# Rescheduling the shared-expert matmuls around the MoE pair loop: two hidden groups ahead of it, two output tiles behind it

A Trainium2 kernel in raw Bass, reviewed for correctness before it was run.

## The reference

~~~python
import numpy as np
import jax
import jax.numpy as jnp
def _softmax(x, axis=-1):
    return jax.nn.softmax(x, axis=axis)
def _gelu(x):
    return jax.nn.gelu(x, approximate=True)
def _silu(x):
    return jax.nn.silu(x)
def _sigmoid(x):
    return jax.nn.sigmoid(x)
def _layernorm(x, axis=-1, eps=1e-05):
    m = jnp.mean(x, axis=axis, keepdims=True)
    v = jnp.var(x, axis=axis, keepdims=True)
    return (x - m) / jnp.sqrt(v + eps)
def _scatter_add(tgt, idx, src, axis=0):
    return tgt.at[idx].add(src)
def _segment_sum(src, seg, n):
    return jax.ops.segment_sum(src, seg, n)
kernel_name = 'mk_gps_d1_gnn_r8_ceea18'
def setup_inputs(seed: int=0):
    np.random.seed(seed)
    _w = jnp.asarray
    def _rec_inputs():
        import jax
        import jax.numpy as jnp
        _gk = jax.random.key(seed)
        x = -0.0002117 + 1 * jax.random.normal(jax.random.fold_in(_gk, 1), (1250, 512), jnp.float32)
        src = jax.random.randint(jax.random.fold_in(_gk, 2), (40000,), 0, 1250, jnp.int32)
        dst = jax.random.randint(jax.random.fold_in(_gk, 3), (40000,), 0, 1250, jnp.int32)
        _o = jnp.argsort(dst, stable=True)
        src = src[_o]
        dst = dst[_o]
        return (x, src, dst)
    x, src, dst = _rec_inputs()
    def _L0_gnn_setup():
        import jax, jax.numpy as jnp
        import numpy as np
        from math import sqrt
        N_NODES = 6250
        N_EDGES = 50000
        D_EMB = 512
        HEADS = 8
        DK = 32
        DV = 32
        key = jax.random.key(seed)
        ks = jax.random.split(key, 8)
        x = jax.random.normal(ks[0], (N_NODES, D_EMB), dtype=jnp.float32)
        edge_index = jax.random.randint(ks[1], (2, N_EDGES), 0, N_NODES, dtype=jnp.int64)
        def lin(k, fan_in, fan_out):
            bound = 1.0 / sqrt(fan_in)
            kw, kb = jax.random.split(k)
            W = jax.random.uniform(kw, (fan_in, fan_out), minval=-bound, maxval=bound, dtype=jnp.float32)
            b = jax.random.uniform(kb, (fan_out,), minval=-bound, maxval=bound, dtype=jnp.float32)
            return (W, b)
        Wk, bk = lin(ks[2], D_EMB, HEADS * DK)
        Wq, bq = lin(ks[3], D_EMB, HEADS * DK)
        Wv, bv = lin(ks[4], D_EMB, HEADS * DV)
        Wa, ba = lin(ks[5], HEADS * DV, D_EMB)
        Wf, bf = lin(ks[6], D_EMB, D_EMB)
        return {'x': x, 'edge_index': edge_index, 'Wk': Wk, 'bk': bk, 'Wq': Wq, 'bq': bq, 'Wv': Wv, 'bv': bv, 'Wa': Wa, 'ba': ba, 'Wf': Wf, 'bf': bf}
    _L0_gnn_all = _L0_gnn_setup()
    _L0_gnn_in = {k: v for k, v in _L0_gnn_all.items() if k in ('Wk', 'bk', 'Wq', 'bq', 'Wv', 'bv', 'Wa', 'ba', 'Wf', 'bf')}
    del _L0_gnn_all
    def _L0_mix_setup():
        import jax, jax.numpy as jnp
        import numpy as np
        D_MODEL = 512
        NUM_HEADS = 8
        HEAD_DIM = D_MODEL // NUM_HEADS
        EPS = 1e-06
        def _feature_map(t):
            return jax.nn.elu(t) + 1.0
        key = jax.random.key(seed)
        ks = jax.random.split(key, 9)
        s = 1.0 / np.sqrt(D_MODEL)
        x = jax.random.normal(ks[0], (4, 1024, D_MODEL), dtype=jnp.float32)
        Wq = jax.random.uniform(ks[1], (D_MODEL, D_MODEL), jnp.float32, -s, s)
        bq = jax.random.uniform(ks[2], (D_MODEL,), jnp.float32, -s, s)
        Wk = jax.random.uniform(ks[3], (D_MODEL, D_MODEL), jnp.float32, -s, s)
        bk = jax.random.uniform(ks[4], (D_MODEL,), jnp.float32, -s, s)
        Wv = jax.random.uniform(ks[5], (D_MODEL, D_MODEL), jnp.float32, -s, s)
        bv = jax.random.uniform(ks[6], (D_MODEL,), jnp.float32, -s, s)
        Wo = jax.random.uniform(ks[7], (D_MODEL, D_MODEL), jnp.float32, -s, s)
        bo = jax.random.uniform(ks[8], (D_MODEL,), jnp.float32, -s, s)
        return {'x': x, 'Wq': Wq, 'bq': bq, 'Wk': Wk, 'bk': bk, 'Wv': Wv, 'bv': bv, 'Wo': Wo, 'bo': bo}
    _L0_mix_all = _L0_mix_setup()
    _L0_mix_in = {k: v for k, v in _L0_mix_all.items() if k in ('Wq', 'bq', 'Wk', 'bk', 'Wv', 'bv', 'Wo', 'bo')}
    del _L0_mix_all
    def _L0_ffn_setup():
        import jax, jax.numpy as jnp
        import numpy as np
        D, E, DR, K, DFF, DSH = (512, 64, 64, 2, 256, 1024)
        TEMP = 0.7
        SHARED_SCALE = 0.25
        EPS = 1e-05
        def _ln(x, g, b):
            m = jnp.mean(x, axis=-1, keepdims=True)
            v = jnp.mean(jnp.square(x - m), axis=-1, keepdims=True)
            return (x - m) * jax.lax.rsqrt(v + EPS) * g + b
        key = jax.random.key(seed)
        ks = jax.random.split(key, 16)
        s = 0.02
        return {'x': jax.random.normal(ks[0], (1, 512, D), dtype=jnp.float32), 'ln1_g': jnp.ones((D,), jnp.float32), 'ln1_b': jnp.zeros((D,), jnp.float32), 'Wr': jax.random.normal(ks[1], (D, DR), jnp.float32) * s, 'codebook': jax.random.normal(ks[2], (E, DR), jnp.float32), 'W1': jax.random.normal(ks[3], (E, D, DFF), jnp.float32) * s, 'b1': jnp.zeros((E, DFF), jnp.float32), 'W2': jax.random.normal(ks[4], (E, DFF, D), jnp.float32) * s, 'b2': jnp.zeros((E, D), jnp.float32), 'Ws1': jax.random.normal(ks[5], (D, DSH), jnp.float32) * s, 'bs1': jnp.zeros((DSH,), jnp.float32), 'Ws2': jax.random.normal(ks[6], (DSH, D), jnp.float32) * s, 'bs2': jnp.zeros((D,), jnp.float32), 'ffln_g': jnp.ones((D,), jnp.float32), 'ffln_b': jnp.zeros((D,), jnp.float32), 'Wf1': jax.random.normal(ks[7], (D, DFF), jnp.float32) * s, 'bf1': jnp.zeros((DFF,), jnp.float32), 'Wf2': jax.random.normal(ks[8], (DFF, D), jnp.float32) * s, 'bf2': jnp.zeros((D,), jnp.float32)}
    _L0_ffn_all = _L0_ffn_setup()
    _L0_ffn_in = {k: v for k, v in _L0_ffn_all.items() if k in ('ln1_g', 'ln1_b', 'Wr', 'codebook', 'W1', 'b1', 'W2', 'b2', 'Ws1', 'bs1', 'Ws2', 'bs2', 'ffln_g', 'ffln_b', 'Wf1', 'bf1', 'Wf2', 'bf2')}
    del _L0_ffn_all
    return {'x': x, 'src': src, 'dst': dst, 'L0_gnn_Wk': _L0_gnn_in['Wk'], 'L0_gnn_bk': _L0_gnn_in['bk'], 'L0_gnn_Wq': _L0_gnn_in['Wq'], 'L0_gnn_bq': _L0_gnn_in['bq'], 'L0_gnn_Wv': _L0_gnn_in['Wv'], 'L0_gnn_bv': _L0_gnn_in['bv'], 'L0_gnn_Wa': _L0_gnn_in['Wa'], 'L0_gnn_ba': _L0_gnn_in['ba'], 'L0_gnn_Wf': _L0_gnn_in['Wf'], 'L0_gnn_bf': _L0_gnn_in['bf'], 'L0_mix_Wq': _L0_mix_in['Wq'], 'L0_mix_bq': _L0_mix_in['bq'], 'L0_mix_Wk': _L0_mix_in['Wk'], 'L0_mix_bk': _L0_mix_in['bk'], 'L0_mix_Wv': _L0_mix_in['Wv'], 'L0_mix_bv': _L0_mix_in['bv'], 'L0_mix_Wo': _L0_mix_in['Wo'], 'L0_mix_bo': _L0_mix_in['bo'], 'L0_ffn_ln1_g': _L0_ffn_in['ln1_g'], 'L0_ffn_ln1_b': _L0_ffn_in['ln1_b'], 'L0_ffn_Wr': _L0_ffn_in['Wr'], 'L0_ffn_codebook': _L0_ffn_in['codebook'], 'L0_ffn_W1': _L0_ffn_in['W1'], 'L0_ffn_b1': _L0_ffn_in['b1'], 'L0_ffn_W2': _L0_ffn_in['W2'], 'L0_ffn_b2': _L0_ffn_in['b2'], 'L0_ffn_Ws1': _L0_ffn_in['Ws1'], 'L0_ffn_bs1': _L0_ffn_in['bs1'], 'L0_ffn_Ws2': _L0_ffn_in['Ws2'], 'L0_ffn_bs2': _L0_ffn_in['bs2'], 'L0_ffn_ffln_g': _L0_ffn_in['ffln_g'], 'L0_ffn_ffln_b': _L0_ffn_in['ffln_b'], 'L0_ffn_Wf1': _L0_ffn_in['Wf1'], 'L0_ffn_bf1': _L0_ffn_in['bf1'], 'L0_ffn_Wf2': _L0_ffn_in['Wf2'], 'L0_ffn_bf2': _L0_ffn_in['bf2']}
def reference(x, src, dst, L0_gnn_Wk, L0_gnn_bk, L0_gnn_Wq, L0_gnn_bq, L0_gnn_Wv, L0_gnn_bv, L0_gnn_Wa, L0_gnn_ba, L0_gnn_Wf, L0_gnn_bf, L0_mix_Wq, L0_mix_bq, L0_mix_Wk, L0_mix_bk, L0_mix_Wv, L0_mix_bv, L0_mix_Wo, L0_mix_bo, L0_ffn_ln1_g, L0_ffn_ln1_b, L0_ffn_Wr, L0_ffn_codebook, L0_ffn_W1, L0_ffn_b1, L0_ffn_W2, L0_ffn_b2, L0_ffn_Ws1, L0_ffn_bs1, L0_ffn_Ws2, L0_ffn_bs2, L0_ffn_ffln_g, L0_ffn_ffln_b, L0_ffn_Wf1, L0_ffn_bf1, L0_ffn_Wf2, L0_ffn_bf2):
    import jax
    import jax.numpy as jnp
    def _L0_gnn_ref(x, edge_index, Wk, bk, Wq, bq, Wv, bv, Wa, ba, Wf, bf):
        import jax, jax.numpy as jnp
        import numpy as np
        from math import sqrt
        N_NODES = 6250
        N_EDGES = 50000
        D_EMB = 512
        HEADS = 8
        DK = 32
        DV = 32
        N = x.shape[0]
        receivers, senders = (edge_index[0], edge_index[1])
        K = (x @ Wk + bk).reshape(N, HEADS, DK)
        Q = (x @ Wq + bq).reshape(N, HEADS, DK)
        V = (x @ Wv + bv).reshape(N, HEADS, DV)
        att = jnp.exp(jnp.einsum('ehd,ehd->eh', Q[receivers], K[senders]) / sqrt(DK))
        denom = jax.ops.segment_sum(att, receivers, num_segments=N)
        att = att / denom[receivers]
        msg = att[:, :, None] * V[senders]
        agg = jnp.zeros((N, HEADS, DV), dtype=V.dtype).at[receivers].add(msg)
        out = jax.nn.relu(agg).reshape(N, HEADS * DV)
        out = jax.nn.relu(out @ Wa + ba)
        out = jax.nn.relu(out @ Wf + bf)
        return x + out
    def _L0_mix_ref(x, Wq, bq, Wk, bk, Wv, bv, Wo, bo):
        import jax, jax.numpy as jnp
        import numpy as np
        D_MODEL = 512
        NUM_HEADS = 8
        HEAD_DIM = D_MODEL // NUM_HEADS
        EPS = 1e-06
        def _feature_map(t):
            return jax.nn.elu(t) + 1.0
        B, N, C = x.shape
        H, D = (NUM_HEADS, HEAD_DIM)
        q = (x @ Wq.T + bq).reshape(B, N, H, D).transpose(0, 2, 1, 3)
        k = (x @ Wk.T + bk).reshape(B, N, H, D).transpose(0, 2, 1, 3)
        v = (x @ Wv.T + bv).reshape(B, N, H, D).transpose(0, 2, 1, 3)
        q = _feature_map(q)
        k = _feature_map(k)
        kv = jnp.einsum('bhnd,bhne->bhde', k, v)
        k_sum = k.sum(axis=2)
        z = jnp.einsum('bhnd,bhd->bhn', q, k_sum)[..., None] + EPS
        out = jnp.einsum('bhnd,bhde->bhne', q, kv) / z
        out = out.transpose(0, 2, 1, 3).reshape(B, N, C)
        return out @ Wo.T + bo
    def _L0_ffn_ref(x, ln1_g, ln1_b, Wr, codebook, W1, b1, W2, b2, Ws1, bs1, Ws2, bs2, ffln_g, ffln_b, Wf1, bf1, Wf2, bf2):
        import jax, jax.numpy as jnp
        import numpy as np
        D, E, DR, K, DFF, DSH = (512, 64, 64, 2, 256, 1024)
        TEMP = 0.7
        SHARED_SCALE = 0.25
        EPS = 1e-05
        def _ln(x, g, b):
            m = jnp.mean(x, axis=-1, keepdims=True)
            v = jnp.mean(jnp.square(x - m), axis=-1, keepdims=True)
            return (x - m) * jax.lax.rsqrt(v + EPS) * g + b
        B, S, _ = x.shape
        T = B * S
        h = _ln(x, ln1_g, ln1_b).reshape(T, D)
        r = h @ Wr
        logits = r @ codebook.T / TEMP
        probs = jax.nn.softmax(logits, axis=-1)
        vals, idx = jax.lax.top_k(probs, K)
        w = vals / jnp.sum(vals, axis=-1, keepdims=True)
        combine = jnp.zeros((T, E), x.dtype).at[jnp.arange(T)[:, None], idx].set(w)
        eh = jax.nn.silu(jnp.einsum('td,edf->tef', h, W1) + b1)
        eo = jnp.einsum('tef,efd->ted', eh, W2) + b2
        moe = jnp.einsum('te,ted->td', combine, eo)
        shared = (jax.nn.silu(h @ Ws1 + bs1) @ Ws2 + bs2) * SHARED_SCALE
        hmoe = (moe + shared).reshape(B, S, D)
        f = _ln(hmoe, ffln_g, ffln_b)
        f = jax.nn.silu(f @ Wf1 + bf1) @ Wf2 + bf2
        return x + hmoe + f
    edge_index = jnp.stack([src, dst])
    xn = _layernorm(x, axis=-1)
    x = x + _L0_gnn_ref(xn, edge_index, L0_gnn_Wk, L0_gnn_bk, L0_gnn_Wq, L0_gnn_bq, L0_gnn_Wv, L0_gnn_bv, L0_gnn_Wa, L0_gnn_ba, L0_gnn_Wf, L0_gnn_bf) + _L0_mix_ref(xn[None], L0_mix_Wq, L0_mix_bq, L0_mix_Wk, L0_mix_bk, L0_mix_Wv, L0_mix_bv, L0_mix_Wo, L0_mix_bo)[0]
    x = x + _L0_ffn_ref(_layernorm(x, axis=-1)[None], L0_ffn_ln1_g, L0_ffn_ln1_b, L0_ffn_Wr, L0_ffn_codebook, L0_ffn_W1, L0_ffn_b1, L0_ffn_W2, L0_ffn_b2, L0_ffn_Ws1, L0_ffn_bs1, L0_ffn_Ws2, L0_ffn_bs2, L0_ffn_ffln_g, L0_ffn_ffln_b, L0_ffn_Wf1, L0_ffn_bf1, L0_ffn_Wf2, L0_ffn_bf2)[0]
    return x
_drawn_inputs = setup_inputs
def setup_inputs(seed=0):
    import zlib
    import numpy as np
    out = dict(_drawn_inputs(seed))
    spreads = {'L0_ffn_ln1_g': (1.0, 0.2),
     'L0_ffn_ln1_b': (0.0, 0.1),
     'L0_ffn_b1': (0.0, 0.1),
     'L0_ffn_b2': (0.0, 0.1),
     'L0_ffn_bs1': (0.0, 0.1),
     'L0_ffn_bs2': (0.0, 0.1),
     'L0_ffn_ffln_g': (1.0, 0.2),
     'L0_ffn_ffln_b': (0.0, 0.1),
     'L0_ffn_bf1': (0.0, 0.1),
     'L0_ffn_bf2': (0.0, 0.1)}
    factors = {}
    for name, (base, spread) in spreads.items():
        noise = np.random.default_rng([zlib.crc32(name.encode()), seed]).standard_normal(out[name].shape)
        drawn = base * np.exp(spread * noise) if base else spread * noise
        out[name] = jnp.asarray(drawn.astype(out[name].dtype))
    for name, factor in factors.items():
        out[name] = (out[name] * factor).astype(out[name].dtype)
    return out
~~~

## The kernel before

This version passed the check below.

Parts that the change does not touch are left out, as marked.

~~~python
from contextlib import ExitStack
import numpy as np
import concourse.bass as bass
from concourse import mybir
F32 = mybir.dt.float32
F32R = mybir.dt.float32r
BF16 = mybir.dt.bfloat16
F16 = mybir.dt.float16
I32 = mybir.dt.int32
U32 = mybir.dt.uint32
ALU = mybir.AluOpType
ACT = mybir.ActivationFunctionType
AX = mybir.AxisListType
N, D, P = 1250, 512, 125
T = N // P
KD = D // 128
EDGES = 40000
EC = EDGES // P
EG = 4
GE = EC // EG
W = 20
NB = 10
WN = W * NB
SLOTS = 3
HEADS, DK = 8, 32
E, TOPK, DFF, DSH = 64, 2, 256, 1024
R = 64
PAIRS0 = E // 2
NP = 52
NB_MAX = 2 * NP
NOBODY = 1 << 20
CHUNKS = [(0, 500), (500, 500), (1000, 250)]
NQ = 1280
THIRDS = [(0, 418), (418, 416), (834, 416)]
WIDE = 418
SETS = HEADS // 2 * len(THIRDS)
TINY = 1.2e-38
COLS = {}
for _name, _n in (("mbq", 4), ("gbq", 2), ("gbk", 2), ("ba", 4), ("bs1", 8), ("bf1", 2), ("g1", 4),
                  ("b1ln", 4), ("gf", 4), ("bfln", 4)):
    COLS[_name] = (sum(n for _, n in COLS.values()), _n)
NCOLS = sum(n for _, n in COLS.values())
ROWS = {"mbk": 0, "mbv": 1, "mbo": 2, "gbf": 3, "bs2": 4, "bf2": 5, "gbv": 6}
class Turns:
    def __init__(self, *stretches):
        self.place, self.who, self.of = {}, [], []
        for ring, base, plan in stretches:
            first = len(self.who)
            for name, consumers in plan:
                for who in consumers:
                    self.place.setdefault(name, []).append(len(self.who))
                    self.who.append(who)
                    self.of.append((ring, base, first))
    def bank(self, name, i):
        g = self.place[name][i]
        ring, base, first = self.of[g]
        return base + (g - first) % ring
    def before(self, name, i):
        g = self.place[name][i]
        ring, _, first = self.of[g]
        return g - ring if g - ring >= first else None
    def filled(self, name, i):
        return self.place[name][i] + 1
    def read(self, g):
        return self.who[g], self.who[:g + 1].count(self.who[g])
    def group_read(self, name, i):
        return self.read(self.place[name][i])
TURNS = Turns((4, 0, [
    ("xnT", ["act", "dve"] * 5),
    ("mix_q", ["act"] * 12),
    ("mix_kv", ["dve"] * 20),
    ("mix_o", ["dve"] * 20),
    ("moT", ["act"] * 10),
    ("mix_wo", ["dve"] * 10),
    ("gnn_qk", ["act"] * 12),
    ("gnn_v", ["dve"] * 10),
    ("cT", ["act", "dve"] * 15),
]), (6, 0, [
    ("gnn_a", ["act"] * 12),
    ("gnn_f", ["dve"] * 10),
    ("hT", ["act", "dve"] * 5),
    ("rT", ["act"] * 3),
    ("logit", ["dve"] * 2),
    ("hidden", ["act"] * 5),
    ("rank", ["dve"] * 3),
    ("base", ["dve"]),
    ("hidden", ["act"]),
    ("combT", ["act"] * 3),
    ("hidden", ["act"]),
    ("owner", ["dve"]),
    ("hidden", ["act"]), ("shared", ["dve"] * 2), ("hidden", ["act"] * 2),
]), (2, 6, [
    ("hidden", ["act"] * 2), ("shared", ["dve"] * 2),
    ("hidden", ["act"] * 4), ("shared", ["dve"] * 2),
    ("hidden", ["act"] * 4), ("shared", ["dve"] * 4),
]), (6, 0, [
    ("fT", ["act", "dve"] * 2), ("f1", ["act"] * 2),
    ("fT", ["act", "dve"] * 2), ("f2", ["dve"] * 4), ("f1", ["act"] * 2),
    ("fT", ["act", "dve"]), ("f2", ["dve"] * 4), ("f1", ["act"] * 2),
    ("f2", ["dve"] * 2),
]))
RING = 6
def steps_before():
    after = {"mix_q": [2, 2, 1] * 4, "mix_kv": [1, 2, 1, 1, 2, 1, 2, 1, 1, 2] * 2,
             "mix_wo": [2, 1, 1, 2, 1, 1, 2, 1, 1, 2], "gnn_qk": [1] * 12, "gnn_v": [1, 0, 1, 0, 1, 0, 1, 0, 1, 1]}
    table, n = {}, 0
    for name in ("mix_q", "mix_kv", "mix_wo", "gnn_qk", "gnn_v"):
        for i, k in enumerate(after[name]):
            table[name, i] = range(n, n + k)
            n += k
    assert n == GE, n
    return table
STEPS = steps_before()
def parts_beside():
    parts = ([("hidden", i, k) for i in (10, 11) for k in range(2)] + [("shared", t, k) for t in (2, 3) for k in range(3)]
             + [("hidden", i, k) for i in range(12, 16) for k in range(2)] + [("shared", t, k) for t in (4, 5) for k in range(3)]
             + [("hidden", i, k) for i in range(16, 20) for k in range(2)] + [("shared", t, k) for t in range(6, 10) for k in range(3)])
    cost = {"hidden": 4 * 250, "shared": 3 * 512}
    total, done, table = sum(cost[p[0]] for p in parts), 0, [[] for _ in range(PAIRS0)]
    for part in parts:
        table[min(PAIRS0 - 1, done * PAIRS0 // total)].append(part)
        done += cost[part[0]]
    return table
BESIDE = parts_beside()
def at_least(eng, sem, value):
    if not isinstance(value, int) or value > 0:
        eng.wait_ge(sem, value)
def block_kernel(nc, A, out):
    ctx = ExitStack()
    with ctx:
        KB = 1024
        base = nc.sbuf_base + (-nc.sbuf_base) % 64
        def at(name, shape, dt, offset):
            return nc.alloc_sbuf_tensor_at(name, shape, dt, offset=base + int(offset))
        def sem(name):
            return ctx.enter_context(nc.semaphore(name))
        fixed = [0]
        def keep(name, shape, dt):
            size = int(np.prod(shape[1:])) * mybir.dt.size(dt)
            off = fixed[0]
            fixed[0] += size + (-size) % 64
            return at(name, shape, dt, off)
        ident = keep("ident", [128, 128], F32)
        cols = keep("cols", [128, NCOLS], F32)
        b1R = at("b1R", [1, 4, DFF], F32, fixed[0])
        rows = keep("rows", [128, len(ROWS), D], F32)
        XR = keep("XR", [P, T, D], F32)
        st = keep("st", [P, T, 6], F32)
        mv = keep("mv", [P, T, 2], F32)
        rs = keep("rs", [P, T], F32)
        nb = keep("nb", [P, T], F32)
        r1 = keep("r1", [P, T], F32)
        rr = keep("rr", [P, T, 2], F32)
        eps2 = keep("eps2", [P, 1], F32)
        eps = keep("eps", [P, 1], F32)
        Wr_s = keep("Wr_s", [128, KD, E], F32)
        cbT_s = keep("cbT_s", [E, E], F32)
        b2_s = keep("b2_s", [E, D], F32)
        spare = keep("spare", [1, 1], F32)
        tiny = keep("tiny", [128, 1], F32)
        counted = keep("counted", [1, 2], F32)
        wtop = keep("wtop", [P, T, TOPK], F32)
        idxg = keep("idxg", [128, 2, 1], U32)
        idxs = keep("idxs", [128, 2, 1], U32)
        lst = keep("lst", [128, NP + 4], U32)
        gat = keep("gat", [128, NP + 4], U32)
        owner = keep("owner", [1, NB_MAX], I32)
        last = keep("last", [1, 1], I32)
        carry = keep("carry", [1, 4, 1], F32)
        one_row = keep("one_row", [1, R], F32)
        levels = keep("levels", [1, 1], I32)
        place_f = keep("place_f", [1, GE], F32)
        place = keep("place", [1, GE], I32)
        gm = keep("gm", [P, 2, GE], F32)
        fixed[0] += (-fixed[0]) % 64
        G = fixed[0]
# ... lines 177 to 184 left out
        V = ph("V", [P, T, HEADS // 2, 3, DK], F32, 80)
# ... lines 186 to 210 left out
        C = ph("C", [P, T, NQ], F32, 20)
# ... lines 212 to 223 left out
        HM = ph("HM", [P, T, D], F32, 20)
# ... lines 225 to 269 left out
        ps = ctx.enter_context(nc.psum_tensor("ps", [128, 8 * 512], F32))
# ... lines 271 to 280 left out
        qk_d = nc.dram_tensor("qk_d", [2, 2, 2 * 128, N], F32, kind="Internal").ap()
        z_d = nc.dram_tensor("z_d", [N, D], F32, kind="Internal").ap()
        y_d = nc.dram_tensor("y_d", [N * TOPK, D], F32, kind="Internal").ap()
        list_d = nc.dram_tensor("list_d", [128 * NP, 1], U32, kind="Internal").ap()
# ... lines 285 to 335 left out
        PARTS = [(0, 112), (112, P)]
        @blk.sync
        def _(sp):
# ... lines 339 to 399 left out
            H = sp.value_load(last[0:1, 0:1], min_val=PAIRS0 // 2 - 1, max_val=NP // 2 - 1)
# ... lines 401 to 419 left out
        def _(gp):
# ... lines 421 to 513 left out
            H = gp.value_load(last[0:1, 0:1], min_val=PAIRS0 // 2 - 1, max_val=NP // 2 - 1)
# ... lines 515 to 533 left out
        def _(v):
            V_ = nc.vector
# ... lines 536 to 708 left out
            L = v.value_load(levels[0:1, 0:1], min_val=1, max_val=N // W + 1)
# ... lines 710 to 853 left out
            v.drain()
            V_.tensor_single_scalar(posw[:, 1, :], posw[:, 0, :], 127, ALU.bitwise_and)
            V_.tensor_single_scalar(posw[:, 2, :], posw[:, 0, :], 7, ALU.logical_shift_right)
            v.drain()
            V_.scalar_tensor_tensor(posi[:, :, :].rearrange("p k t -> p (k t)"), posw[:, 1, :], float(NP), posw[:, 2, :], ALU.mult, ALU.add)
            v.drain().then_inc(pos_made, 1)
            reads("owner", 0)
            V_.tensor_scalar(owner[:, :], bank(TURNS.bank("owner", 0), NB_MAX, 1), float(E - 1), None, ALU.min).then_inc(dve_read, 1)
            V_.tensor_scalar(last_i[:, :], base_s[0:1, E:E + 1], 1.0 / R, -1.0, ALU.mult, ALU.add)
            v.drain()
            V_.tensor_single_scalar(last[:, :], last_i[:, :], 2, ALU.logical_shift_right)
            v.drain().then_inc(owner_made, 1)
            def shared_sum(t):
                reads("shared", t)
                V_.scalar_tensor_tensor(HM[:, t, :], bank(TURNS.bank("shared", t), D, P), 0.25, row("bs2"), ALU.mult, ALU.add).then_inc(dve_read, 1)
            def rows_turned(p, u):
                v.wait_ge(tr_done, p + 1)
                at_least(v, h_done, p - 1)
                for k in range(KD):
                    i = V_.tensor_scalar(hgT[:, u, k, :], bank(u, 128, 128, k * 128), col("g1", k), col("b1ln", k), ALU.mult, ALU.add)
                i.then_inc(tr_read, 1)
            def hidden_turned(p, u):
                v.wait_ge(x_done, p + 1)
                at_least(v, e_done, p - 1)
                V_.tensor_copy(ehT[:, u, :, :], bank(3, DFF, 128, DFF * u).rearrange("p (m n) -> p m n", m=2)).then_inc(x_read, 1)
            for t in range(2):
                shared_sum(t)
            v.wait_ge(lst_in, 16)
            V_.tensor_single_scalar(gat[:, :], lst[:, :], 1, ALU.logical_shift_right)
            v.drain().then_inc(gat_made, 1)
            rows_turned(0, 0)
            for p in range(PAIRS0):
                rows_turned(p + 1, (p + 1) % 2)
                hidden_turned(p, p % 2)
                for name, t, part in BESIDE[p]:
                    if name == "shared" and part == 2:
                        shared_sum(t)
            H = v.value_load(last[0:1, 0:1], min_val=PAIRS0 // 2 - 1, max_val=NP // 2 - 1)
            with v.If(H > PAIRS0 // 2 - 1):
                with v.Fori(PAIRS0 // 2 - 1, H) as h:
                    for u in range(2):
                        rows_turned(2 * h + u + 3, 1 - u)
                        hidden_turned(2 * h + u + 2, u)
            def f_read(t):
                reads("fT", t)
                for k in range(KD):
                    i = V_.tensor_scalar(fT[:, k, t * P:t * P + P], bank(TURNS.bank("fT", t), P, 128, k * P),
                                         col("gf", k), col("bfln", k), ALU.mult, ALU.add)
                i.then_inc(dve_read, 1)
            def output(t):
                reads("f2", t)
                if t >= 2:
                    v.wait_ge(out_sent[t % 2], 16 * len(PARTS) * (t // 2))
                V_.tensor_tensor(outS[:, t % 2, :], bank(TURNS.bank("f2", t), D, P), XR[:, t, :], ALU.add).then_inc(dve_read, 1)
                v.drain().then_inc(out_made, 1)
            v.wait_ge(xy_kept, 2 * T)
            for t in range(T + 3):
                if t < T:
                    v.wait_ge(yt_in[t % 2], 16 * len(PARTS) * (t // 2 + 1))
                    V_.scalar_tensor_tensor(HM[:, t, :], Yt[:, t % 2, 0, :], wtop[:, t, 0:1], HM[:, t, :], ALU.mult, ALU.add)
                    v.drain()
                    V_.scalar_tensor_tensor(HM[:, t, :], Yt[:, t % 2, 1, :], wtop[:, t, 1:2], HM[:, t, :], ALU.mult, ALU.add)
                    v.drain().then_inc(yt_used, 1)
                    spread(HM[:, t, :], mv, t, f_var)
                if 1 <= t <= T:
                    if t >= 3:
                        v.wait_ge(filled, TURNS.filled("fT", t - 3))
                    norm_tile(fz[:, (t - 1) % 2, :], HM[:, t - 1, :], mv, t - 1, f_std).then_inc(fz_made, 1)
                    V_.tensor_tensor(XR[:, t - 1, :], XR[:, t - 1, :], HM[:, t - 1, :], ALU.add)
                if t >= 3 and t % 2:
                    f_read(t - 2)
                if t == T:
                    for i in range(4):
                        output(i)
            for i in range(4, T):
                output(i)
        @blk.scalar
        def _(a):
            S_ = nc.scalar
            def reads(name, i):
                a.wait_ge(filled, TURNS.filled(name, i))
            for j, w in enumerate(("src", "dst")):
                for p0, p1 in PARTS:
                    a.dma_start(e_i[p0:p1, j, :], A[w][p0:p1, :]).then_inc(edges_in, 16)
            a.dma_start(cols[:, :], A["cols"]).then_inc(cols_in, 16)
            def x_std(i):
                a.wait_ge(ln_var, i + 1)
                S_.activation(rs[:, 2 * i:2 * i + 2].unsqueeze(2), mv[:, 2 * i:2 * i + 2, 1:2], ACT.Sqrt, bias=eps[:, :]).then_inc(ln_std, 1)
            def xnT_read(t):
                reads("xnT", t)
                S_.copy(xnT[:, :, t * P:t * P + P], bank(TURNS.bank("xnT", t), 4 * P).rearrange("p (k n) -> p k n", k=4)).then_inc(act_read, 1)
            def x_norm(i):
                a.wait_ge(rs_made, i + 1)
                t = 2 * i
                S_.activation(xn[:, t, :], xs[:, t, :], ACT.Identity, bias=nb[:, t:t + 1], scale=rs[:, t:t + 1]).then_inc(xn_made[0], 1)
            a.wait_ge(consts, 1)
            S_.activation(spare[:, :], eps[0:1, :], ACT.Sqrt, bias=eps[0:1, :])
            x_std(0)
            for i in range(1, 5):
                x_std(i)
                x_norm(i - 1)
                if i >= 2:
                    xnT_read(2 * i - 4)
            x_norm(4)
            xnT_read(6)
            xnT_read(8)
            for t in range(T):
                S_.activation(XR[:, t, :], xs[:, t, :], ACT.Identity, bias=nb[:, t:t + 1], scale=r1[:, t:t + 1]).then_inc(xr_set, 1)
            a.wait_ge(cols_in, 16)
            for m in range(KD):
                for c, (o, n) in enumerate(CHUNKS):
                    i = 3 * m + c
                    reads("mix_q", i)
                    if i >= 2:
                        a.wait_ge(qT_made, i - 1)
# ... lines 969 to 998 left out
                if i:
                    a.wait_ge(head_kept, i)
                S_.activation(rden[:, 0:w], sums_of(i, 0, 128, w), ACT.Identity, bias=tiny[:, :]).then_inc(den_kept, 1)
            for n in range(SETS * T):
                i, s, pair, o, w = set_of(n)
                a.wait_ge(s_made, n + 1)
                b = scores_of(n, w)
                S_.activation(b, b, ACT.Exp, scale=float(DK) ** -0.5).then_inc(s_exp, 1)
                if s == 1 and i >= 1:
                    keep_den(i - 1)
            keep_den(SETS - 1)
            for m in range(KD):
                for c, (o, n) in enumerate(CHUNKS):
                    i = 3 * m + c
                    reads("gnn_a", i)
                    S_.activation(h1T[:, m, o:o + n], bank(TURNS.bank("gnn_a", i), n), ACT.Relu, bias=col("ba", m)).then_inc(act_read, 1)
            def std_tile(mvt, t, var, done):
                a.wait_ge(var, t + 1)
                S_.activation(rs[:, t:t + 1], mvt[:, t, 1:2], ACT.Sqrt, bias=eps[:, :]).then_inc(done, 1)
            def both_stds(t):
                a.wait_ge(y_var, t + 1)
                S_.activation(rr[:, t, 0:1], mv[:, t, 1:2], ACT.Sqrt, bias=eps[:, :])
                S_.activation(rr[:, t, 1:2], mv[:, t, 1:2], ACT.Sqrt, bias=eps2[:, :], scale=1.0 + 1e-5).then_inc(y_std, 1)
            def keep_sum(t):
                a.wait_ge(z_made, t + 1)
                S_.activation(XR[:, t, :], XR[:, t, :], ACT.Identity, bias=nb[:, t:t + 1], scale=r1[:, t:t + 1]).then_inc(xy_kept, 1)
            for t in range(T):
                both_stds(t)
                if t:
                    keep_sum(t - 1)
            keep_sum(T - 1)
            for t in range(0, T, 2):
                reads("hT", t)
                for k in range(KD):
                    i = S_.activation(hT[:, k, t * P:t * P + P], bank(TURNS.bank("hT", t), P, 128, k * P), ACT.Identity,
                                      bias=col("b1ln", k), scale=col("g1", k))
                i.then_inc(act_read, 1)
            for c, (o, n) in enumerate(CHUNKS):
                reads("rT", c)
                S_.copy(rTs[:, o:o + n], bank(TURNS.bank("rT", c), n, E)).then_inc(act_read, 1)
            a.wait_ge(lmax_made, 1)
            for t in range(T):
                S_.activation(prob[:, t, :], prob[:, t, :], ACT.Exp, bias=sm[:, 0, t:t + 1], accum_out=sm[:, 1, t:t + 1]).then_inc(prob_exp, 1)
            def shared_hidden(i):
                c, g = divmod(i, 4)
                if c >= 2 and g == 0:
                    a.wait_ge(filled, TURNS.filled("shared", 2 * c - 3))
                reads("hidden", i)
                for k in range(2):
                    j = S_.activation(hsT[:, c % 2, 2 * g + k, :], bank(TURNS.bank("hidden", i), 250, 128, 250 * k), ACT.Silu, bias=col("bs1", 2 * g + k))
                j.then_inc(act_read, 1)
            a.wait_ge(z_out, 16 * T)
            for i in range(6):
                shared_hidden(i)
            for c, tiles in enumerate(((0, 4), (4, 4), (8, 2))):
                reads("combT", c)
                S_.copy(combT[:, tiles[0] * P:(tiles[0] + tiles[1]) * P], bank(TURNS.bank("combT", c), tiles[1] * P, E)).then_inc(act_read, 1)
            for i in range(6, 10):
                shared_hidden(i)
            def hidden(p, u):
                a.wait_ge(h_done, p + 1)
                at_least(a, x_done, p - 1)
                S_.activation(eh[:, u, :], bank(2, DFF, 128, DFF * u), ACT.Silu).then_inc(h_read, 1)
            def result(p, g, u):
                a.wait_ge(e_done, p + 1)
                at_least(a, y_out[u], 16 * g)
                S_.copy(eo[:, u, :], bank(4 + u, D)).then_inc(e_read, 1)
            for p in range(PAIRS0):
                hidden(p, p % 2)
                if p:
                    result(p - 1, (p - 1) // 2, (p - 1) % 2)
                for name, i, part in BESIDE[p]:
                    if name == "hidden" and part == 1:
                        shared_hidden(i)
            H = a.value_load(last[0:1, 0:1], min_val=PAIRS0 // 2 - 1, max_val=NP // 2 - 1)
            with a.If(H > PAIRS0 // 2 - 1):
                with a.Fori(PAIRS0 // 2 - 1, H) as h:
                    hidden(2 * h + 2, 0)
                    result(2 * h + 1, h, 1)
                    hidden(2 * h + 3, 1)
                    result(2 * h + 2, h + 1, 0)
            result(2 * H + 1, H, 1)
            def f_read(t):
                reads("fT", t)
                for k in range(KD):
                    i = S_.activation(fT[:, k, t * P:t * P + P], bank(TURNS.bank("fT", t), P, 128, k * P), ACT.Identity,
                                      bias=col("bfln", k), scale=col("gf", k))
                i.then_inc(act_read, 1)
            def f1_read(c):
                o, n = CHUNKS[c]
                for m in range(2):
                    i = 2 * c + m
                    reads("f1", i)
                    S_.activation(f1T[:, m, o:o + n], bank(TURNS.bank("f1", i), n), ACT.Silu, bias=col("bf1", m)).then_inc(act_read, 1)
            for t in range(T):
                std_tile(mv, t, f_var, f_std)
                if t >= 2 and t % 2 == 0:
                    f_read(t - 2)
                if t == 5:
                    f1_read(0)
            f1_read(1)
            f_read(8)
            f1_read(2)
        @blk.tensor
        def _(pe):
            MM = nc.tensor.matmul
            def turn(name, i):
                g = TURNS.before(name, i)
                if g is not None:
                    who, count = TURNS.read(g)
                    pe.wait_ge(act_read if who == "act" else dve_read, count)
                return TURNS.bank(name, i)
            def read_by_now(name, i):
                who, count = TURNS.group_read(name, i)
                pe.wait_ge(act_read if who == "act" else dve_read, count)
            pe.wait_ge(consts, 1)
            for t in range(T):
# ... lines 1116 to 1119 left out
                i.then_inc(filled, 1)
            read_by_now("xnT", 8)
            read_by_now("xnT", 9)
            pe.wait_ge(mwq_in, 16)
            def counts(s, b):
# ... lines 1125 to 1141 left out
            def sum_kv(t):
                pe.wait_ge(kf_made, t + 1)
                read_by_now("mix_kv", 2 * t + 1)
                for p in range(KD):
                    i = MM(bank(6 + p // 2, 129, 128, (p % 2) * 129), kf[:, t % 2, p * 128:p * 128 + 128], vt[:, t % 2, p, :],
# ... lines 1147 to 1167 left out
            for t in range(T):
                read_by_now("mix_o", 2 * t + 1)
                b = turn("moT", t)
                for k in range(KD):
# ... lines 1172 to 1174 left out
            for t in range(T):
                read_by_now("moT", t)
                b = turn("mix_wo", t)
                for k in range(KD):
# ... lines 1179 to 1196 left out
            L = pe.value_load(levels[0:1, 0:1], min_val=1, max_val=N // W + 1)
# ... lines 1198 to 1210 left out
            for u in range(26, 30):
                read_by_now("cT", u)
            def scores(n):
                i, s, pair, o, w = set_of(n)
# ... lines 1215 to 1243 left out
            for m in range(KD):
                for c, (o, n) in enumerate(CHUNKS):
# ... lines 1246 to 1248 left out
                    i.then_inc(filled, 1)
            read_by_now("gnn_a", 11)
            for t in range(T):
                b = turn("gnn_f", t)
# ... lines 1253 to 1255 left out
            for t in range(T):
# ... lines 1257 to 1260 left out
                i.then_inc(filled, 1)
            read_by_now("hT", 8)
            read_by_now("hT", 9)
            pe.wait_ge(small_in, 48)
            for c, (o, n) in enumerate(CHUNKS):
# ... lines 1266 to 1268 left out
                i.then_inc(filled, 1)
            read_by_now("rT", 2)
            for c in range(2):
                b = turn("logit", c)
# ... lines 1273 to 1275 left out
            pe.wait_ge(ws1_in, 16)
            pe.wait_ge(ws2_in, 16)
            def shared_hidden(i, half):
                c, g = divmod(i, 4)
                b = turn("hidden", i) if half == 0 else TURNS.bank("hidden", i)
                for k in range(KD):
                    j = MM(bank(b, 250, 128, 250 * half), Ws1_s[:, k, (2 * g + half) * 128:(2 * g + half + 1) * 128],
                           hT[:, k, c * 250:c * 250 + 250], start=k == 0, stop=k == KD - 1)
                if half:
                    j.then_inc(filled, 1)
            def shared_rows(t, third):
                if third == 0:
                    read_by_now("hidden", 4 * (t // 2) + 3)
                    b = turn("shared", t)
                    MM(bank(b, D, P), combT[:, t * P:t * P + P], b2_s[:, :], start=True, stop=False)
                b = TURNS.bank("shared", t)
                for k in ((0, 1), (2, 3, 4), (5, 6, 7))[third]:
                    i = MM(bank(b, D, P), hsT[:, t // 2 % 2, k, (t % 2) * P:(t % 2) * P + P], Ws2_s[:, k, :], start=False, stop=k == DSH // 128 - 1)
                if third == 2:
                    i.then_inc(filled, 1)
            def whole_hidden(i):
                for half in range(2):
                    shared_hidden(i, half)
            for i in range(5):
                whole_hidden(i)
            pe.wait_ge(m_made, 1)
            b = turn("rank", 0)
            for q in range(T):
                i = MM(bank(b, P, E), Mb[:, q, :], ones[:, 0:P], start=q == 0, stop=q == T - 1)
            i.then_inc(filled, 1)
            for c in range(2):
                b = turn("rank", 1 + c)
                for t in range(5 * c, 5 * c + 5):
                    o = (t - 5 * c) * E
                    for q in range(t + 1):
                        i = MM(bank(b, E, P, o), (ltri if q == t else ones)[:, :], Mb[:, q, :], start=q == 0, stop=q == t)
                i.then_inc(filled, 1)
            pe.wait_ge(blocks_made, 1)
            b = turn("base", 0)
            MM(bank(b, E + 1, P), nblk[:, :], triS[:, :], start=True, stop=True)
            MM(bank(b, 1, E, E + 1), triI[:, :], nblk[:, 0:1], start=True, stop=True).then_inc(filled, 1)
            whole_hidden(5)
            pe.wait_ge(comb_made, 1)
            for c, (t0, n) in enumerate(((0, 4), (4, 4), (8, 2))):
                b = turn("combT", c)
                for t in range(n):
                    i = nc.tensor.transpose(bank(b, P, E, t * P), prob[:, t0 + t, :], ident[0:P, 0:P])
                i.then_inc(filled, 1)
            read_by_now("combT", 2)
            whole_hidden(6)
            pe.wait_ge(passed_made, 1)
            b = turn("owner", 0)
            MM(bank(b, NB_MAX, P), ones[0:E, 0:P], passed[:, :], start=True, stop=True).then_inc(filled, 1)
            whole_hidden(7)
            for t in range(2):
                for third in range(3):
                    shared_rows(t, third)
            whole_hidden(8)
            whole_hidden(9)
            read_by_now("owner", 0)
            read_by_now("hidden", 9)
            read_by_now("shared", 1)
            def transposes(p, g, u):
                pe.wait_ge(zg_in[u], 16 * g + 16)
                at_least(pe, tr_read, p - 1)
                for k in range(KD):
                    i = nc.tensor.transpose(bank(u, 128, 128, k * 128), Zg[:, u, k:D:KD], ident[:, :])
                i.then_inc(tr_done, 1)
            def hidden(p, g, u):
                pe.wait_ge(tr_read, p + 1)
                at_least(pe, h_read, p - 1)
                for j in range(2):
                    pe.wait_ge(w1_in[2 * u + j], 32 * g + 32)
                for j in range(2):
                    MM(bank(2, DFF, 128, DFF * u)[R * j:R * j + R], one_row[:, :], b1R[:, 2 * u + j, :],
                       start=True, stop=False, skip_group_check=True)
                for k in range(KD):
                    for j in range(2):
                        i = MM(bank(2, DFF, 128, DFF * u)[R * j:R * j + R], hgT[:, u, k, R * j:R * j + R], W1[2 * u + j][:, k, :],
                               start=False, stop=k == KD - 1, skip_group_check=True)
                i.then_inc(h_done, 1)
            def hidden_transposes(p, u):
                pe.wait_ge(h_read, p + 1)
                at_least(pe, x_read, p - 1)
                for m in range(2):
                    i = nc.tensor.transpose(bank(3, 128, 128, DFF * u + 128 * m), eh[:, u, m:DFF:2], ident[:, :])
                i.then_inc(x_done, 1)
            def result(p, g, u):
                pe.wait_ge(x_read, p + 1)
                at_least(pe, e_read, p - 1)
                for j in range(2):
                    pe.wait_ge(w2_in[2 * u + j], 16 * g + 16)
                for m in range(2):
                    for j in range(2):
                        i = MM(bank(4 + u, D)[R * j:R * j + R], ehT[:, u, m, R * j:R * j + R], W2[2 * u + j][:, m, :],
                               start=m == 0, stop=m == 1, skip_group_check=True)
                i.then_inc(e_done, 1)
            transposes(0, 0, 0)
            for p in range(PAIRS0):
                transposes(p + 1, (p + 1) // 2, (p + 1) % 2)
                hidden(p, p // 2, p % 2)
                if p:
                    result(p - 1, (p - 1) // 2, (p - 1) % 2)
                hidden_transposes(p, p % 2)
                for name, i, part in BESIDE[p]:
                    if name == "hidden":
                        shared_hidden(i, part)
                    else:
                        shared_rows(i, part)
            H = pe.value_load(last[0:1, 0:1], min_val=PAIRS0 // 2 - 1, max_val=NP // 2 - 1)
            with pe.If(H > PAIRS0 // 2 - 1):
                with pe.Fori(PAIRS0 // 2 - 1, H) as h:
                    transposes(2 * h + 3, h + 1, 1)
                    hidden(2 * h + 2, h + 1, 0)
                    result(2 * h + 1, h, 1)
                    hidden_transposes(2 * h + 2, 0)
                    transposes(2 * h + 4, h + 2, 0)
                    hidden(2 * h + 3, h + 1, 1)
                    result(2 * h + 2, h + 1, 0)
                    hidden_transposes(2 * h + 3, 1)
            result(2 * H + 1, H, 1)
            pe.wait_ge(tr_read, 2 * H + 3)
            pe.wait_ge(h_read, 2 * H + 2)
            pe.wait_ge(x_read, 2 * H + 2)
            pe.wait_ge(e_read, 2 * H + 2)
            def f_transposed(tiles):
                for t in tiles:
                    pe.wait_ge(fz_made, t + 1)
                    b = turn("fT", t)
                    for k in range(KD):
                        i = nc.tensor.transpose(bank(b, P, 128, k * P), fz[:, t % 2, k:D:KD], ident[0:P, 0:P])
                    i.then_inc(filled, 1)
            def f1(c):
                o, n = CHUNKS[c]
                last = (o + n) // P - 1
                read_by_now("fT", last)
                read_by_now("fT", last - 1)
                for m in range(2):
                    b = turn("f1", 2 * c + m)
                    for k in range(KD):
                        i = MM(bank(b, n), Wf1_s[:, k, m:DFF:2], fT[:, k, o:o + n], start=k == 0, stop=k == KD - 1)
                    i.then_inc(filled, 1)
            def f2(tiles):
                for t in tiles:
                    read_by_now("f1", 2 * min(2, t // 4) + 1)
                    b = turn("f2", t)
                    for k in range(2):
                        i = MM(bank(b, D, P), f1T[:, k, t * P:t * P + P], Wf2_s[:, k, :], start=k == 0, stop=k == 1)
                    i.then_inc(filled, 1)
            pe.wait_ge(wf1_in, 16)
            pe.wait_ge(wf2_in, 16)
            f_transposed(range(0, 4))
            f1(0)
            f_transposed(range(4, 8))
            f2(range(0, 4))
            f1(1)
            f_transposed(range(8, T))
            f2(range(4, 8))
            f1(2)
            f2(range(8, T))
def kernel(**inputs):
    import concourse.bacc as bacc
    from concourse.bass_utils import run_bass_kernel_spmd
    g = {k: np.asarray(a) for k, a in inputs.items()}
    def pk(a, k):
        return a.reshape(128, k)
    def kp(a):
        return a.reshape(-1, 128).T
    cols = np.concatenate([
        kp(g["L0_mix_bq"]), kp(g["L0_gnn_bq"]), kp(g["L0_gnn_bk"]), pk(g["L0_gnn_ba"], 4), kp(g["L0_ffn_bs1"]),
        pk(g["L0_ffn_bf1"], 2), pk(g["L0_ffn_ln1_g"], 4), pk(g["L0_ffn_ln1_b"], 4), pk(g["L0_ffn_ffln_g"], 4),
        pk(g["L0_ffn_ffln_b"], 4)], axis=1)
    gbv = np.zeros(D, np.float32)
    gbv[:HEADS * DK] = g["L0_gnn_bv"]
    rows = np.stack([g["L0_mix_bk"], g["L0_mix_bv"], g["L0_mix_bo"], g["L0_gnn_bf"], g["L0_ffn_bs2"], g["L0_ffn_bf2"], gbv])
    arrays = {
        "x": g["x"], "cols": cols, "rows": rows,
        "src": g["src"].reshape(EC, P).T, "dst": g["dst"].reshape(EC, P).T,
        "mWqT": g["L0_mix_Wq"].T, "mWkT": g["L0_mix_Wk"].T, "mWvT": g["L0_mix_Wv"].T, "mWoT": g["L0_mix_Wo"].T,
# ... lines 1455 to 1460 left out
    A = {k[3:]: nc.dram_tensor(k, a.shape, mybir.dt.from_np(a.dtype), kind="ExternalInput").ap() for k, a in arrays.items()}
    out = nc.dram_tensor("out_dram", (N, D), F32, kind="ExternalOutput").ap()
# ... lines 1463 to 1466 left out
~~~

## The change

The shared expert's work is interleaved with the routed-expert pairs so that TensorE stays fed. This version thins that interleaving. Hidden groups 10 and 11 run before the pair loop in the six-bank ring, and output tiles 8 and 9 run after the last pair's result, where TensorE would otherwise wait for the gathered rows and the final layer norm. VectorE adds tiles 8 and 9 into `HM` just before its final loop reaches tile 8, and the bank plan and `parts_beside` are adjusted to the new order.

~~~diff
--- before.py
+++ after.py
@@ -87,11 +87,11 @@
     ("hidden", ["act"]),
     ("combT", ["act"] * 3),
     ("hidden", ["act"]),
     ("owner", ["dve"]),
-    ("hidden", ["act"]), ("shared", ["dve"] * 2), ("hidden", ["act"] * 2),
+    ("hidden", ["act"]), ("shared", ["dve"] * 2), ("hidden", ["act"] * 4),
 ]), (2, 6, [
-    ("hidden", ["act"] * 2), ("shared", ["dve"] * 2),
+    ("shared", ["dve"] * 2),
     ("hidden", ["act"] * 4), ("shared", ["dve"] * 2),
     ("hidden", ["act"] * 4), ("shared", ["dve"] * 4),
 ]), (6, 0, [
     ("fT", ["act", "dve"] * 2), ("f1", ["act"] * 2),
@@ -111,11 +111,11 @@
     assert n == GE, n
     return table
 STEPS = steps_before()
 def parts_beside():
-    parts = ([("hidden", i, k) for i in (10, 11) for k in range(2)] + [("shared", t, k) for t in (2, 3) for k in range(3)]
+    parts = ([("shared", t, k) for t in (2, 3) for k in range(3)]
              + [("hidden", i, k) for i in range(12, 16) for k in range(2)] + [("shared", t, k) for t in (4, 5) for k in range(3)]
-             + [("hidden", i, k) for i in range(16, 20) for k in range(2)] + [("shared", t, k) for t in range(6, 10) for k in range(3)])
+             + [("hidden", i, k) for i in range(16, 20) for k in range(2)] + [("shared", t, k) for t in (6, 7) for k in range(3)])
     cost = {"hidden": 4 * 250, "shared": 3 * 512}
     total, done, table = sum(cost[p[0]] for p in parts), 0, [[] for _ in range(PAIRS0)]
     for part in parts:
         table[min(PAIRS0 - 1, done * PAIRS0 // total)].append(part)
@@ -907,8 +907,12 @@
                 V_.tensor_tensor(outS[:, t % 2, :], bank(TURNS.bank("f2", t), D, P), XR[:, t, :], ALU.add).then_inc(dve_read, 1)
                 v.drain().then_inc(out_made, 1)
             v.wait_ge(xy_kept, 2 * T)
             for t in range(T + 3):
+                if t == 8:
+                    for u in (8, 9):
+                        shared_sum(u)
+                    v.drain()
                 if t < T:
                     v.wait_ge(yt_in[t % 2], 16 * len(PARTS) * (t // 2 + 1))
                     V_.scalar_tensor_tensor(HM[:, t, :], Yt[:, t % 2, 0, :], wtop[:, t, 0:1], HM[:, t, :], ALU.mult, ALU.add)
                     v.drain()
@@ -1052,9 +1056,9 @@
                 shared_hidden(i)
             for c, tiles in enumerate(((0, 4), (4, 4), (8, 2))):
                 reads("combT", c)
                 S_.copy(combT[:, tiles[0] * P:(tiles[0] + tiles[1]) * P], bank(TURNS.bank("combT", c), tiles[1] * P, E)).then_inc(act_read, 1)
-            for i in range(6, 10):
+            for i in range(6, 12):
                 shared_hidden(i)
             def hidden(p, u):
                 a.wait_ge(h_done, p + 1)
                 at_least(a, x_done, p - 1)
@@ -1329,12 +1333,12 @@
             whole_hidden(7)
             for t in range(2):
                 for third in range(3):
                     shared_rows(t, third)
-            whole_hidden(8)
-            whole_hidden(9)
+            for i in range(8, 12):
+                whole_hidden(i)
             read_by_now("owner", 0)
-            read_by_now("hidden", 9)
+            read_by_now("hidden", 11)
             read_by_now("shared", 1)
             def transposes(p, g, u):
                 pe.wait_ge(zg_in[u], 16 * g + 16)
                 at_least(pe, tr_read, p - 1)
@@ -1393,8 +1397,11 @@
                     hidden(2 * h + 3, h + 1, 1)
                     result(2 * h + 2, h + 1, 0)
                     hidden_transposes(2 * h + 3, 1)
             result(2 * H + 1, H, 1)
+            for t in (8, 9):
+                for third in range(3):
+                    shared_rows(t, third)
             pe.wait_ge(tr_read, 2 * H + 3)
             pe.wait_ge(h_read, 2 * H + 2)
             pe.wait_ge(x_read, 2 * H + 2)
             pe.wait_ge(e_read, 2 * H + 2)
~~~

## The check

The check is the build for the chip, then a run in the instruction-level simulator with its race detector on. The run must end, and the outputs must be finite and agree with the reference within bounds. The ways it can end:

A. it passes
B. a data race: two accesses to the same memory (SBUF, PSUM or DRAM) that nothing orders, a PSUM bank conflict among them
C. a semaphore race: a wait that different increments can meet, or an increment or clear that is not ordered with a wait and can change what the wait sees
D. deadlock or hang: instructions wait on each other for ever, whether the build finds the cycle, the simulator stops, or the run times out
E. NaN or inf turns up in an output or on the way
F. wrong values: finite, but they differ from the reference by more than the check allows
G. a read of memory that was never written or still holds another tile's data, or an access out of bounds
H. the build refuses the kernel: no space, an operand or instruction that the hardware rules do not allow, or a check of the builder such as low-precision accumulation
I. the chip stops the program with an error

## The review, before the run

**Counting protocol (riskiest).** `filled`, `act_read` and `dve_read` are running totals. `Turns.read(g)` returns `self.who[:g + 1].count(self.who[g])`, so every TensorE wait assumes each engine reads its banks in exactly the plan's order. Each moved piece must keep that order on all three engines.

TensorE order matches the plan. It fills hidden 7, shared 0–1, hidden 8–11, shared 2–3, hidden 12–15, shared 4–5, hidden 16–19 and shared 6–7, then shared 8–9 after `result(2 * H + 1, H, 1)`, then fT.

ScalarE order matches too. It reads `range(6, 12)` before the pairs and 12–19 beside them.

VectorE order does not match. The plan puts shared 8 and 9 before every fT turn. VectorE now reads them at `if t == 8:` of the final loop, after `f_read(1)` at t=3, `f_read(3)` at t=5 and `f_read(5)` at t=7.

**Numbers for `dve_read`.**
- The first stretch has 5+20+20+10+10+15 = 80 VectorE reads, and the second has 24, giving 104.
- Shared 2–7 bring it to 110.
- By plan, shared 8 and 9 are counts 111 and 112, fT 1 is 113 and fT 3 is 114.
- In the new code VectorE has only 110 on entering the final loop. `f_read(1)` makes it 111 and `f_read(3)` makes it 112.

**TensorE.** After `f_transposed(range(0, 4))` comes `f1(0)`. With `CHUNKS[0] = (0, 500)`, `last` is 3, so `read_by_now("fT", last)` waits for `dve_read` >= 114. The total stands at 112.

**Can VectorE supply the missing two?**
- The stretches hold 134, 59 and 16 turns, so fT 0–3 are `filled` 210–213, f1 0–1 are 214–215 and fT 4 is 216.
- At t=7 VectorE executes `v.wait_ge(filled, TURNS.filled("fT", t - 3))`, which needs fT 4, or 216.
- TensorE fills fT 4 only in `f_transposed(range(4, 8))`, after `f1(0)`. `filled` stays at 213.
- The `shared_sum` calls at t=8 are never reached. `f_read(5)` at t=7 has the same dependence.

ScalarE reaches `f1_read(0)` after `std_tile` for t=5 and waits for 214. It cannot help either. This is a closed cycle that does not depend on the data: TensorE waits on VectorE's t=8, and VectorE's t=7 waits on TensorE.

The old version read tiles 8 and 9 beside the pairs, so 114 was reached at t=5.

**PSUM.** Hidden 8–11 and shared 0–1 are the last six turns on banks 0–5. `read_by_now("hidden", 11)`, `read_by_now("shared", 1)` and the owner wait free those banks before `transposes`. Banks 6–7 alternate through ring 2. Shared 8 and 9 wait for the reads of shared 6 and 7, and fT uses banks 0–5. Safe.

**`hsT`.** Hidden 8–11 write slot 0 after the wait for shared 1. Hidden 16–19 rewrite it after shared 5, and shared 8–9 read it after `read_by_now("hidden", 19)`. Nothing in the pair loop shown rewrites that slot. Safe.

**`HM`.** Tiles 8 and 9 would be summed and drained before the `Yt` additions at t=8 and 9. This placement is right for the data but wrong for the counter.

**Lifetime in SBUF.** `hsT`, `combT` and `Ws2_s` now live past the dynamic pairs. If `Yt`, `fz` or the `Wf1_s`/`Wf2_s` loads overlay them under a guard weaker than `filled`, a data race would appear earlier. The layout and the DMA waits are not shown, so this stays open.

**Arithmetic, shapes and dtypes.** These are unchanged. `parts_beside` drops the moved parts, redistributes the rest over the pairs and keeps their order.

**Least trust.** The `if t == 8:` block in VectorE's final loop, set against `read_by_now("fT", last)` in `f1(0)`.

Chances: A 3%, B 8%, C 2%, D 83%, E 0.5%, F 1%, G 1.5%, H 0.5%, I 0.5%.

Forecast: D.

## The result

The version deadlocked.

~~~text
DeadlockException: Deadlock detected!
simulate(): machine quiescent with 17 timeline(s) still parked — deadlock:
  core 0 I-1329: parked on SemWait { wait: SyncWait { sync_type: semaphore, id: 209, ant_name: Some("out_made"), wait_mode: sem_ge_imm, wait_value: Some(1), wait_reg: None }, receive_overhead_ns: 0 }
  core 0 I-4752: parked on SemWait { wait: SyncWait { sync_type: semaphore, id: 131, ant_name: Some("filled"), wait_mode: sem_ge_imm, wait_value: Some(216), wait_reg: None }, receive_overhead_ns: 11 }
  core 0 I-5808: parked on SemWait { wait: SyncWait { sync_type: semaphore, id: 131, ant_name: Some("filled"), wait_mode: sem_ge_imm, wait_value: Some(214), wait_reg: None }, receive_overhead_ns: 8 }
  core 0 I-5810: parked on DeviceAcquire { device: Engine { engine: Activation, component: WAIT_STAGE }, role: OTHER, parts: DeviceParts { mask: 65535, mode: 0 } }
  core 0 I-5812: parked on DeviceAcquire { device: Engine { engine: Activation, component: WAIT_STAGE }, role: OTHER, parts: DeviceParts { mask: 65535, mode: 0 } }
  core 0 I-5814: parked on DeviceAcquire { device: Engine { engine: Activation, component: WAIT_STAGE }, role: OTHER, parts: DeviceParts { mask: 65535, mode: 0 } }
  core 0 I-5815: parked on DeviceAcquire { device: Engine { engine: Activation, component: WAIT_STAGE }, role: OTHER, parts: DeviceParts { mask: 65535, mode: 0 } }
  core 0 I-5816: parked on DeviceAcquire { device: Engine { engine: Activation, component: WAIT_STAGE }, role: OTHER, parts: DeviceParts { mask: 65535, mode: 0 } }
  core 0 I-5817: parked on DeviceAcquire { device: Engine { engine: Activation, component: WAIT_STAGE }, role: OTHER, parts: DeviceParts { mask: 65535, mode: 0 } }
  core 0 I-5819: parked on DeviceAcquire { device: Engine { engine: Activation, component: WAIT_STAGE }, role: OTHER, parts: DeviceParts { mask: 65535, mode: 0 } }
  core 0 I-5821: parked on DeviceAcquire { device: Engine { engine: Activation, component: WAIT_STAGE }, role: OTHER, parts: DeviceParts { mask: 65535, mode: 0 } }
  core 0 I-5825: parked on DeviceAcquire { device: Engine { engine: Activation, component: ISSUE_QUEUE }, role: OTHER, parts: DeviceParts { mask: 65535, mode: 0 } }
  core 0 I-9555: parked on SemWait { wait: SyncWait { sync_type: semaphore, id: 133, ant_name: Some("dve_read"), wait_mode: sem_ge_imm, wait_value: Some(114), wait_reg: None }, receive_overhead_ns: 12 }
[cut]
~~~

## The repair

A later version passed the same check. Against the failing version:

~~~diff
--- before.py
+++ after.py
@@ -902,22 +902,20 @@
                 i.then_inc(dve_read, 1)
             def output(t):
                 reads("f2", t)
                 if t >= 2:
                     v.wait_ge(out_sent[t % 2], 16 * len(PARTS) * (t // 2))
                 V_.tensor_tensor(outS[:, t % 2, :], bank(TURNS.bank("f2", t), D, P), XR[:, t, :], ALU.add).then_inc(dve_read, 1)
                 v.drain().then_inc(out_made, 1)
             v.wait_ge(xy_kept, 2 * T)
             for t in range(T + 3):
-                if t == 8:
-                    for u in (8, 9):
-                        shared_sum(u)
-                    v.drain()
+                if t in (1, 2):
+                    shared_sum(7 + t)
                 if t < T:
                     v.wait_ge(yt_in[t % 2], 16 * len(PARTS) * (t // 2 + 1))
                     V_.scalar_tensor_tensor(HM[:, t, :], Yt[:, t % 2, 0, :], wtop[:, t, 0:1], HM[:, t, :], ALU.mult, ALU.add)
                     v.drain()
                     V_.scalar_tensor_tensor(HM[:, t, :], Yt[:, t % 2, 1, :], wtop[:, t, 1:2], HM[:, t, :], ALU.mult, ALU.add)
                     v.drain().then_inc(yt_used, 1)
                     spread(HM[:, t, :], mv, t, f_var)
                 if 1 <= t <= T:
                     if t >= 3:
~~~

## Why

**The fault.** `Turns.read(g)` turns a place in the plan into a running total with `self.who[:g + 1].count(self.who[g])`. A wait on `dve_read` built on it assumes that VectorE reads its banks in plan order. The plan puts shared 8 and 9 before every fT turn. TensorE fills them in that order, but the new VectorE block does not read them in it:

`if t == 8:`
`for u in (8, 9):`
`shared_sum(u)`

VectorE's two fT reads that `f1(0)` depends on come earlier in the same loop. `if t >= 3 and t % 2:` calls `f_read(t - 2)`, so `f_read(1)` runs at t=3 and `f_read(3)` at t=5.

**The totals.** VectorE has 80 reads in the first stretch and 24 in the second. Shared 2 to 7 add six beside the pairs, so the final loop starts at 110. The plan numbers shared 8 and 9 as 111 and 112, fT 1 as 113 and fT 3 as 114. In the failing order `f_read(1)` produces 111 and `f_read(3)` produces 112.

The stretches hold 134, 59 and 16 turns. The last filled turn before fT is therefore 209, fT 0 to 3 are 210 to 213, f1 0 is 214 and fT 4 is 216.

**The code order on each engine.**
- TensorE runs `f_transposed(range(0, 4))`, then `f1(0)`, then `f_transposed(range(4, 8))`. Inside `f1(0)`, `last` is 3, and `read_by_now("fT", last)` comes before any matmul of f1.
- VectorE runs `f_read(1)` at t=3 and `f_read(3)` at t=5. At t=7 it waits on `TURNS.filled("fT", t - 3)`, and only at t=8 does it run the two `shared_sum` calls.
- ScalarE runs `f1_read(0)` when t is 5.

**The cycle.**
- TensorE waits at `f1(0)` for `dve_read` 114 and holds `filled` at 213.
- VectorE waits at t=7 for `filled` 216, which only the later `f_transposed(range(4, 8))` can give, and it holds `dve_read` at 112.
- The two missing increments lie behind VectorE's own wait, so neither engine can move.

The tool shows this state: `dve_read` with `wait_value: Some(114)` and `filled` with `wait_value: Some(216)`. The wait on `filled` 214 is ScalarE's `f1_read(0)`, with more Activation work queued behind it. It is a victim of the cycle and not part of it. The `out_made` wait for 1 is also downstream, because the first `output` runs at t=10.

**The repair.** It removes the block at t=8 and adds `if t in (1, 2):` with `shared_sum(7 + t)`. VectorE then makes 111 at t=1 and 112 at t=2, and `f_read(1)` and `f_read(3)` make 113 and 114. TensorE passes `f1(0)`, fills f1 and then fT 4, and the wait at t=7 is met.

The early reads add no cycle of their own. They need `filled` 208 and 209. TensorE reaches those fills once `result(2 * H + 1, H, 1)` is issued, and they need only the reads of shared 6 and 7 and of hidden 19, all done beside the pairs.

This is a cure: no wait is loosened, and the reading order again equals the plan. Dropping the block's `v.drain()` has nothing to do with the deadlock. `HM` tiles 8 and 9 are now written at t=1 and t=2 and used at t=8 and t=9, with drains in the trips between.

The rest of the change survives the repair untouched: hidden 10 and 11 ahead of the pairs, the new `parts_beside`, and shared 8 and 9 filled after the last result. None of it caused the deadlock.

**Not settled.** Four of the 17 parked timelines are cut. The tool names no engine for the `filled` 216 and `dve_read` 114 waits; the code order assigns them. The lines that wait for `out_made` are left out.

## On a chip

It would hang on a chip too: the cycle consists of the kernel's own semaphore waits and does not depend on data or timing. The Trainium skill's page "Debugging Trainium Hangs" names an unsatisfiable set of semaphore waits as a cause of kernel hangs, and says an execute that outlives its timeout returns `NRT_TIMEOUT` or status 1204. No chip run of this version is shown.

## The review in hindsight

The review was right. What decided it was checking each engine's reading order against the plan separately. TensorE and ScalarE matched, and VectorE was found to read shared 8 and 9 after fT 1 and fT 3.

It then did not stop at an order mismatch, which alone could have meant a late wait or a race. It put numbers on it: 110 on entering the loop, 112 after `f_read(3)`, and 114 wanted by `f1(0)`. It also asked "Can VectorE supply the missing two?" and closed that with the t=7 wait for 216. The tool printed 114, 216 and ScalarE's 214, all three as the review had computed them.

It left open whether `hsT`, `combT` and `Ws2_s`, kept alive past the pairs, meet an overlay too early. The failing run ended in the deadlock, and its message reports nothing about that place. The repaired version keeps the same late use and passed the check with the race detector on, so no race was found there. No real flaw shows.

## What to carry to other kernels

When a running count stands for "buffer n has been read", moving one consumer changes the meaning of the counts between its old place and its new place on that engine. After such a move, write out the order for the producer and for each consumer and compare each with the table that produces the wait values. Then check with numbers whether any increment sits behind a wait that, through another engine, needs that increment. A place that is right for the data, such as just before the tile's first use, can still be wrong for the counter.
